# A change to a kernel

A Trainium2 kernel in raw Bass. Each change is traced through the code before it is run; then its result is given, and at the end why.

## The inputs

From the reference program:

~~~python
kernel_name = 'mk_adj_resnorm_d2_adj_r2_7dd7e8'
~~~

The reference program's inputs, by name, type and shape:

~~~text
x: float32 [64, 128, 128]
adj: float32 [64, 128, 128]
nodemask: float32 [64, 128]
L0_gnn_W1: float32 [5, 128, 256]
L0_gnn_b1: float32 [5, 256]
L0_gnn_W2: float32 [5, 256, 128]
L0_gnn_b2: float32 [5, 128]
L0_gnn_fusion_w: float32 [5]
L1_gnn_weight: float32 [5, 128, 128]
L1_gnn_w_ih: float32 [384, 128]
L1_gnn_w_hh: float32 [384, 128]
L1_gnn_b_ih: float32 [384]
L1_gnn_b_hh: float32 [384]
~~~

## The kernel

This version passes the check below. Parts that the changes do not touch are left out, as marked.

~~~python
import concourse.bass as bass
from concourse import mybir
from contextlib import ExitStack
B, N, D = 64, 128, 128
GROUPS = [list(range(25)), [0, 1, 2, 3, 4, 5, 6, 7, 8], [0, 9, 10, 11, 12, 13, 14],
          [6, 7, 8, 12, 13, 14], [3, 4, 5, 9, 10, 11]]
NG = len(GROUPS)
FN = 25
NP = 32
PACK = 128 // NP
HID = 256
HC = HID // 128
LAYERS = 5
GATES = 3 * D
EPS = 1e-5
CB = 16
CHUNKS = B // CB
SB = 4
SLOTS = CB // SB
COLS = SB * N
WINDOWS = LAYERS * SLOTS * CHUNKS
PER = LAYERS * SLOTS
TILES = [(0, 4, b) for b in range(0, CB, 4)] + [(1, 8, 0), (1, 8, 8)] + [(g, 16, 0) for g in (2, 3, 4)]
NT = len(TILES)
ROWS = [len(GROUPS[g]) * k for g, k, _ in TILES]
TA = [t for t in range(NT) if TILES[t][0] == 0]
TB = [t for t in range(NT) if TILES[t][0] != 0]
OFF = {}
for half in (TA, TB):
# ... lines 30 to 33 left out
COLS_A, COLS_B = sum(ROWS[t] for t in TA), sum(ROWS[t] for t in TB)
def runs(nodes):
    out = []
    for i, v in enumerate(nodes):
        if out and v == out[-1][1] + out[-1][2]:
            out[-1][2] += 1
        else:
            out.append([i, v, 1])
    return [tuple(r) for r in out]
def visit_of(k):
    return (k // PER) * SLOTS + k % SLOTS
def layer_of(k):
    return (k % PER) // SLOTS
class Window:
    def __init__(self, k):
        self.k, self.sg, self.i, self.l, self.slot = k, k // PER, k % PER, layer_of(k), k % SLOTS
        self.prev, self.old = (k - 1) % SLOTS, (k - 2) % SLOTS
        self.turn = None if k < 1 else "step" if layer_of(k - 1) < LAYERS - 1 else "leave"
        self.out = None if k < 2 else "step" if layer_of(k - 2) < LAYERS - 1 else "leave"
        coming = visit_of(k + 2) if k + 2 < WINDOWS else B // SB
        self.enter = coming if layer_of(k + 2) == 0 and coming < B // SB else None
        self.feed = self.out == "step" or self.enter is not None
        self.left = visit_of(k - 2) if self.out == "leave" else None
        self.turned = None if self.out != "step" else (k - 2) // PER * (PER - SLOTS) + (k - 2) % PER
class Plan:
    ADJ, Y, HA, HB, SA, SB, OA, OB, GATHER, BACK, REST = 2, 3, 4, 5, 6, 7, 7, 8, 9, 10, (12, 13)
    DEGREES, POWER, SCALED, SPREAD = 8, 10, 11, 12
    ONES = {2: 0, 5: 1, 11: 2, 13: 3}
# ... lines 62 to 65 left out
HALVES = (range(SB // 2), range(SB // 2, SB))
EVERY = range(SB)
def made(k):
    return SLOTS + 1 if k == SLOTS - 1 else SLOTS if k == SLOTS else k + 1
def adjacency_in(c):
    return Plan.Y if c == 1 else Plan.ADJ
def next_chunk(w):
    return w.sg + 1 if w.sg + 1 < CHUNKS else None
def stats1(w):
    c = next_chunk(w)
    return None if c is None or w.i not in Plan.STATS1 else c * SLOTS + Plan.STATS1[w.i]
def apply1(w):
    c = w.sg if w.i < 2 else w.sg + 1
    return [] if c == 0 or c >= CHUNKS else [(c * SLOTS + j, HALVES[h]) for j, h in Plan.APPLY1.get(w.i, [])]
def stats2(w):
    return None if w.sg == 0 or w.i not in Plan.STATS2 else (w.sg - 1) * SLOTS + Plan.STATS2[w.i]
def apply2(w):
    return [] if w.sg == 0 else [((w.sg - 1) * SLOTS + j, HALVES[h]) for j, h in Plan.APPLY2.get(w.i, [])]
ALL_WINDOWS = [Window(k) for k in range(WINDOWS)]
def build(nc, x, adj, nodemask, W1, b1, W2, b2, fusion_w, weight, w_ih, w_hh, b_ih, b_hh, out):
    f32, f32r = mybir.dt.float32, mybir.dt.float32r
    ALU, ACT, AX = mybir.AluOpType, mybir.ActivationFunctionType, mybir.AxisListType
    ctx = ExitStack()
    with ctx:
        ctx.enter_context(nc.allow_non_contiguous_dma(reason="small rows of the adjacency"))
        def sb(name, shape, dt=f32):
            return ctx.enter_context(nc.sbuf_tensor(name, shape, dt))
        def sem(name):
            return ctx.enter_context(nc.semaphore(name))
        xn = sb("xn", [128, B, D])
# ... lines 96 to 104 left out
        cg = sb("cg", [128, 2, COLS])
        ng = sb("ng", [128, 2, COLS])
        dg = sb("dg", [128, 2, COLS])
        wh = sb("wh", [128, 2, GATES], f32r)
        wf = sb("wf", [128, LAYERS, 2, GATES], f32r)
        ident = sb("ident", [128, 128])
        w1 = sb("w1", [128, NG, HID])
        w2 = sb("w2", [128, NG, HC, D])
        rows = sb("rows", [NG * HC + NG + 6, 128])
        biasc = sb("biasc", [128, NG * HC + NG + 6])
        maskr = sb("maskr", [B, N])
        maskc = sb("maskc", [128, B])
        gb = sb("gb", [128, 2])
        fw = sb("fw", [128, NG])
        fmx = sb("fmx", [128, 1])
        spare = sb("spare", [128, 1])
        euler = sb("euler", [128, NG])
        fsum = sb("fsum", [128, 1])
        fb2 = sb("fb2", [128, NG])
        ac = sb("ac", [128, CHUNKS, NT, FN])
        member = sb("member", [128, NT, FN])
        unit = sb("unit", [128, NT, FN])
        ksel = {k: sb(f"ksel{k}", [128, k]) for k in (4, 8, 16)}
        am = sb("am", [128, NT, FN])
        deg = sb("deg", [128, NT])
        safe = sb("safe", [128, NT])
        zero = sb("zero", [128, NT])
        dinv = sb("dinv", [128, CHUNKS, NT])
        minus_half = sb("minus_half", [128, NT])
        xt = sb("xt", [128, NT, D])
        s2 = sb("s2", [128, NT, D])
        bda = sb("bda", [128, COLS_A])
        bdb = sb("bdb", [128, COLS_B])
        na = sb("na", [128, COLS_A])
        nb = sb("nb", [128, COLS_B])
        ya = sb("ya", [128, COLS_A])
        yb = sb("yb", [128, COLS_B])
# ... lines 142 to 152 left out
        st2, ag2 = sb("st2", [128, SLOTS, SB, 6]), sb("ag2", [128, SLOTS, SB, 2])
        rs2, nm2 = sb("rs2", [128, SLOTS, SB]), sb("nm2", [128, SLOTS, SB])
        P = [ctx.enter_context(nc.psum_tensor(f"p{i}", [128, 512], f32)) for i in range(8)]
        PR, PH, PZ, PI, PT, PG, PL, PM = P
        WF_BANKS = (3, 4, 6, 7, 3)
        ALONE = dict(adj=(P[0], P[2]), y=(P[5], P[4]), ha=(P[0], P[2]), hb=(P[5], P[3]), s=(P[4], P[1], P[0]),
                     o=(P[2], P[5]))
        BACK0 = (P[4], P[1], P[7], P[2])
        SHARED = dict(adj=(PL, PM), y=(PL, PM), ha=(PL, PM), hb=(PL, PM), s=(PL, PM, PL), o=(PM, PL), f=PM)
        def banks(c):
            return SHARED if c else ALONE
        def b1c(g, c):
            return biasc[:, g * HC + c:g * HC + c + 1]
        BI = NG * HC + NG
        bin_, bhn = biasc[:, BI + 2:BI + 3], biasc[:, BI + 5:BI + 6]
        wir_in, whr_in, fw_in, w_in, mask_in, wl_in, w1_in, w2_in, xt_in, xta_in, xt_pool_in, xa_in = map(sem, (
            "wir_in", "whr_in", "fw_in", "w_in", "mask_in", "wl_in", "w1_in", "w2_in", "xt_in", "xta_in", "xt_pool_in", "xa_in"))
        x0_in, a0_in = [sem(f"x0_in{h}") for h in range(2)], [sem(f"a0_in{h}") for h in range(2)]
        ac_in = [sem(f"ac{c}_in") for c in range(CHUNKS)]
        ac_act_in = sem("ac_act_in")
        ac_pool_in = [sem(f"ac{c}_pool_in") for c in range(2)]
        wit_ok, wlt_ok, table_ok, sub_ok, f0_ps, x0_ok, a0_ok = map(sem, (
            "wit_ok", "wlt_ok", "table_ok", "sub_ok", "f0_ps", "x0_ok", "a0_ok"))
        ident_ok, ac_zero, dve_c, pool_c, exp_ok = map(sem, ("ident_ok", "ac_zero", "dve_c", "pool_c", "exp_ok"))
        prep_t, prep_a, prep_f, prep_hi, prep_lo, fw_ok, b_ok = map(sem, (
            "prep_t", "prep_a", "prep_f", "prep_hi", "prep_lo", "fw_ok", "b_ok"))
        prep_c, deg_ok, pow_ok, am_ok, bda_ok, bdb_ok = map(sem, ("prep_c", "deg_ok", "pow_ok", "am_ok", "bda_ok", "bdb_ok"))
        t_ps, y_ps, h_ps, s_ps, o_ps, f_ps = map(sem, ("t_ps", "y_ps", "h_ps", "s_ps", "o_ps", "f_ps"))
        na_ok, nb_ok, ya_ok, yb_ok, ha_ok, hb0_ok, hb1_ok, sa_ok, sb_ok, oa_ok, ob_ok, x_ok, a_ok = map(sem, (
            "na_ok", "nb_ok", "ya_ok", "yb_ok", "ha_ok", "hb0_ok", "hb1_ok", "sa_ok", "sb_ok", "oa_ok", "ob_ok", "x_ok", "a_ok"))
        r_ps, i_ps, z_ps, T_ps, X_ps, F_ps, G_ps = map(sem, ("r_ps", "i_ps", "z_ps", "T_ps", "X_ps", "F_ps", "G_ps"))
        r_ok, z_ok, n_ok, t1_ok, c_ok, d_ok, e_ok, h_ok = map(sem, ("r_ok", "z_ok", "n_ok", "t1_ok", "c_ok", "d_ok", "e_ok", "h_ok"))
        hi_ok, lo_ok, nat_ok, ghi_ok, glo_ok = map(sem, ("hi_ok", "lo_ok", "nat_ok", "ghi_ok", "glo_ok"))
        bn1, ln1_st, ln1_rs, ln1_ok, sum_ok, bn2, ln2_st, ln2_rs, ln2_ok, out_ok = map(sem, (
            "bn1", "ln1_st", "ln1_rs", "ln1_ok", "sum_ok", "bn2", "ln2_st", "ln2_rs", "ln2_ok", "out_ok"))
        gathered, dev1, dev2, ln1_dve, ln1_pool, hT_ok = map(sem, (
            "gathered", "dev1", "dev2", "ln1_dve", "ln1_pool", "hT_ok"))
        block = ctx.enter_context(nc.Block())
        def tile_rows(dram, c, t):
            g, k, b0 = TILES[t]
            for i, v, n in runs(GROUPS[g]):
                yield i * k, n * k, dram[c * CB + b0:c * CB + b0 + k, v:v + n, :].rearrange("k n d -> n k d")
        def load_adj_rows(eng, c, tiles, done):
            for t in tiles:
                for r0, n, src in tile_rows(adj, c, t):
                    eng.dma_start(ac[r0:r0 + n, c, t, :], src[:, :, 0:FN]).then_inc(done, 16)
        def load_x_rows(eng, c, tiles, done):
            for t in tiles:
                for r0, n, src in tile_rows(x, c, t):
                    eng.dma_start(xt[r0:r0 + n, t, :], src).then_inc(done, 16)
        def load_half(eng, dst, src, b, done):
            eng.dma_start(dst[:, b:b + CB // 2, :], src[b:b + CB // 2, :, :].rearrange("b n d -> n b d")).then_inc(done, 16)
        def load_chunk(eng, c):
            for dst, src in ((xn, x), (an, adj)):
                for b in (c * CB, c * CB + CB // 2):
                    load_half(eng, dst, src, b, xa_in)
        def group_cols(g):
            mine = [t for t in TB if TILES[t][0] == g]
            return OFF[mine[0]], OFF[mine[-1]] + ROWS[mine[-1]]
        def n_runs(tiles):
            return sum(len(runs(GROUPS[TILES[t][0]])) for t in tiles)
        SP_ADJ, ACT_ADJ, POOL_ADJ = TB[0:2] + TB[3:4] + TA[0:1], TB[2:3] + TA[1:2], TB[4:5] + TA[2:4]
        SP_ADJ1, POOL_ADJ1 = TA, TB
        XT_SP, XT_POOL = TB[0:3], TB[3:5]
        def gather_parts():
            rows_ = fused[:].rearrange("p (b n) -> p b n", n=NP)
            def cols(g):
                a, b = group_cols(g)
                return part[:, a:b]
            yield 1, 0, (rows_[:, :, 0:9].rearrange("p (t k) n -> p t k n", t=2),
                         cols(1).rearrange("p (t n k) -> p t k n", t=2, n=9))
# ... lines 224 to 229 left out
        ADDS = 5
        @block.sync
        def _(sp):
            sp.wait_ge(ac_zero, 1)
            load_adj_rows(sp, 0, SP_ADJ, ac_in[0])
            load_x_rows(sp, 0, TA, xta_in)
            load_x_rows(sp, 0, XT_SP, xt_in)
            sp.dma_start(w2[:], W2.rearrange("g (c h) d -> h g c d", c=HC)).then_inc(w2_in, 16)
            sp.wait_ge(ac_zero, 2)
            load_adj_rows(sp, 1, SP_ADJ1, ac_in[1])
            for h in range(2):
                load_half(sp, xn, x, h * CB // 2, x0_in[h])
                load_half(sp, an, adj, h * CB // 2, a0_in[h])
            sp.wait_ge(y_ps, 2)
            load_x_rows(sp, 1, range(NT), xt_in)
            for c in range(1, CHUNKS):
                if c >= 2:
                    sp.wait_ge(xa_in, 64 * (c - 1))
                load_chunk(sp, c)
                if c >= 2:
                    load_adj_rows(sp, c, range(NT), ac_in[c])
            def leave(visit):
                sp.wait_ge(ln2_ok, visit + 1)
                b = visit * SB
                sp.dma_start(out[b:b + SB, :, :].rearrange("b n d -> n b d"), xn[:, b:b + SB, :]).then_inc(out_ok, 16)
            for c in range(2, CHUNKS):
                sp.wait_ge(y_ps, 2 * c)
                load_x_rows(sp, c, range(NT), xt_in)
                if c == 3:
                    for slot in range(SLOTS):
                        leave(slot)
            for visit in range(SLOTS, B // SB):
                leave(visit)
            sp.wait_ge(out_ok, 16 * (B // SB))
        def counter(eng, signal):
            n = [0]
            def link(ins):
                n[0] += 1
                ins.then_inc(signal, 1)
                eng.wait_ge(signal, n[0])
            return link
        @block.gpsimd
        def _(pool):
            link = counter(pool, pool_c)
            nc.gpsimd.memset(ac[:, 0], 0.0).then_inc(ac_zero, 1)
            link(nc.gpsimd.memset(ident[:], 0.0))
            nc.gpsimd.affine_select(out=ident[:], in_=ident[:], compare_op=ALU.not_equal, fill=1.0, base=0,
                                    pattern=[[-1, 128]], channel_multiplier=1).then_inc(ident_ok, 1)
            load_adj_rows(pool, 0, POOL_ADJ, ac_pool_in[0])
            nc.gpsimd.memset(euler[:], 2.718281828459045)
            link(nc.gpsimd.memset(minus_half[:], -0.5))
            pool.dma_start(fw[:], fusion_w.partition_broadcast(128)).then_inc(fw_in, 16)
            load_x_rows(pool, 0, XT_POOL, xt_pool_in)
            def power(c):
                pool.wait_ge(deg_ok, c + 1)
                for some in (slice(0, len(TA)), slice(len(TA), NT)) if c == 0 else (slice(0, NT),):
                    nc.gpsimd.tensor_tensor(dinv[:, c, some], safe[:, some], minus_half[:, some], ALU.pow).then_inc(pow_ok, 1)
            def spread(c):
                pool.wait_ge(am_ok, c + 1)
                if c:
                    pool.wait_ge(t_ps, 2 * c)
                    a_t = am[0:ROWS[0], 0:4, :]
                    d = bda[0:ROWS[0], :].rearrange("p (a m k) -> p a m k", a=4, k=4)
                    nc.gpsimd.tensor_tensor(d, a_t.unsqueeze(3).to_broadcast([ROWS[0], 4, FN, 4]),
                                            ksel[4][0:ROWS[0], :].unsqueeze(1).unsqueeze(1).to_broadcast([ROWS[0], 4, FN, 4]),
                                            ALU.mult).then_inc(bda_ok, 1)
                for t0, nt, pieces in ((4, 2, [(0, 0, 1, 9)]), (6, 1, [(0, 0, 1, 1), (1, 9, 1, 6)]),
                                       (7, 1, [(0, 6, 2, 3)]), (8, 1, [(0, 3, 2, 3)])):
                    k, r, o = TILES[t0][1], ROWS[t0], OFF[t0]
                    a_t = am[0:r, t0:t0 + nt, :]
                    for i, v, s, n in pieces:
                        src = a_t[:, :, v:v + n] if s == 1 else a_t[:, 0, v:v + 12].rearrange("p (s m) -> p s m", s=2)[:, :, 0:n]
                        a = nt * s
                        d = bdb[0:r, o + i * k:o + i * k + a * n * k].rearrange("p (a m k) -> p a m k", a=a, k=k)
                        last = nc.gpsimd.tensor_tensor(
                            d, src.unsqueeze(3).to_broadcast([r, a, n, k]),
                            ksel[k][0:r, :].unsqueeze(1).unsqueeze(1).to_broadcast([r, a, n, k]), ALU.mult)
                    last.then_inc(bdb_ok, 1)
            def ones(visit):
                if visit < SLOTS:
                    pool.wait_ge(a0_in[visit // 2], 16)
                else:
                    pool.wait_ge(xa_in, 64 * (visit // SLOTS))
                ab = an[:, visit * SB:(visit + 1) * SB, :]
                nc.gpsimd.tensor_scalar(ab, ab, 0.0, 0.0, ALU.is_equal, ALU.is_equal).then_inc(a_ok, 1)
            def gather(c):
                pool.wait_ge(oa_ok, c + 1)
                for g, done, (into, these) in gather_parts():
                    pool.wait_ge(ob_ok, (NG - 1) * c + g)
                    if done:
                        pool.wait_ge(gathered, ADDS * c + done)
                    nc.gpsimd.tensor_tensor(into, into, these, ALU.add).then_inc(gathered, 1)
            def norm1(visit):
                o = visit % SLOTS
                pool.wait_ge(ln1_rs, visit + 1)
                for q in HALVES[1]:
                    xq = xn[:, visit * SB + q, :]
                    last = nc.gpsimd.tensor_scalar(xq, xq, rs1[:, o, q:q + 1], nm1[:, o, q:q + 1], ALU.mult, ALU.add)
                last.then_inc(ln1_pool, 1)
            def deviation(ag, rs, nm, done, visit):
                nc.gpsimd.tensor_scalar(rs, ag[:, :, 1], EPS, 1.0, ALU.add, ALU.mult).then_inc(done, 1)
                nc.gpsimd.tensor_scalar(nm, ag[:, :, 0], -1.0, 0.0, ALU.mult, ALU.add).then_inc(done, 1)
                pool.wait_ge(done, 3 * visit + 1)
                nc.gpsimd.tensor_tensor(rs, rs, minus_half[:, 0:SB], ALU.pow).then_inc(done, 1)
                pool.wait_ge(done, 3 * visit + 3)
                return nc.gpsimd.tensor_tensor(nm, nm, rs, ALU.mult)
            def deviation1(visit):
                pool.wait_ge(ln1_st, visit + 1)
                o = visit % SLOTS
                deviation(ag1[:, o], rs1[:, o], nm1[:, o], dev1, visit).then_inc(ln1_rs, 1)
            def deviation2(visit):
                pool.wait_ge(ln2_st, visit + 1)
                o = visit % SLOTS
                deviation(ag2[:, o], rs2[:, o], nm2[:, o], dev2, visit).then_inc(ln2_rs, 1)
            power(0)
            spread(0)
            nc.gpsimd.memset(ac[:, 1:], 0.0).then_inc(ac_zero, 1)
            link(nc.gpsimd.memset(fused[:], 0.0))
            load_adj_rows(pool, 1, POOL_ADJ1, ac_pool_in[1])
            pool.dma_start(maskr[:], nodemask).then_inc(mask_in, 16)
            pool.wait_ge(sub_ok, 1)
            nc.gpsimd.tensor_tensor(fw[:], euler[:], fw[:], ALU.pow).then_inc(exp_ok, 1)
            ones(2)
            deviation1(0)
            deviation1(1)
            norm1(1)
            ones(3)
            deviation1(2)
            norm1(2)
            power(1)
            for w in ALL_WINDOWS:
                c = next_chunk(w)
                if c is not None and w.i == Plan.GATHER:
                    gather(c)
                pool.wait_ge(n_ok, w.k + 1)
                nc.gpsimd.tensor_tensor(dg[:, w.k % 2, :], hT[:, w.slot, :], ng[:, w.k % 2, :], ALU.subtract).then_inc(d_ok, 1)
                if w.k == 0:
                    deviation1(3)
                    norm1(3)
                if w.k == 1:
                    spread(1)
                if stats1(w) is not None:
                    deviation1(stats1(w))
                if stats2(w) is not None:
                    deviation2(stats2(w))
                if c is not None and w.i in Plan.ONES:
                    ones(c * SLOTS + Plan.ONES[w.i])
                if w.sg + 2 < CHUNKS and w.i == Plan.POWER:
                    power(w.sg + 2)
                if w.sg + 2 < CHUNKS and w.i == Plan.SPREAD:
                    spread(w.sg + 2)
            for visit in range((CHUNKS - 1) * SLOTS, B // SB):
                deviation2(visit)
        @block.scalar
        def _(act):
            act.dma_start(wir, w_ih.rearrange("(c e) d -> e c d", c=3)).then_inc(wir_in, 16)
            act.wait_ge(ac_zero, 1)
            load_adj_rows(act, 0, ACT_ADJ, ac_act_in)
            act.dma_start(wl, weight.rearrange("l c e -> c l e")).then_inc(wl_in, 16)
            act.dma_start(whr, w_hh.rearrange("(c e) d -> e c d", c=3)).then_inc(whr_in, 16)
            def load_rows(r0, src):
                act.dma_start(rows[r0:r0 + src.shape[0], :], src).then_inc(w_in, 16)
            def high_weights(l):
                act.wait_ge(prep_f, l + 1)
                nc.scalar.copy(wf[:, l, 0, :], P[WF_BANKS[l]][:, 0:GATES]).then_inc(prep_hi, 1)
            def adjacency(c):
                act.wait_ge(t_ps, 2 * c + 1)
                bank = banks(c)["adj"][0]
                for t in TA:
                    r, o = ROWS[t], OFF[t]
                    nc.scalar.activation(na[0:r, o:o + r], bank[0:r, o:o + r], ACT.Identity,
                                         scale=dinv[0:r, c, t:t + 1]).then_inc(na_ok, 1)
            def neighbours(c):
                act.wait_ge(y_ps, 2 * c + 1)
                nc.scalar.copy(ya[:], banks(c)["y"][0][:, 0:COLS_A]).then_inc(ya_ok, 1)
            def hidden_a(c):
                for h in range(HC):
                    act.wait_ge(h_ps, 4 * c + 1 + h)
                    nc.scalar.activation(ha[:, h, :], banks(c)["ha"][h][:, 0:COLS_A], ACT.Relu, bias=b1c(0, h)).then_inc(ha_ok, 1)
            def hidden_b1(c):
                act.wait_ge(h_ps, 4 * c + 4)
                for g in range(1, NG):
                    a, b = group_cols(g)
                    last = nc.scalar.activation(hb[:, 1, a:b], banks(c)["hb"][1][:, a:b], ACT.Relu, bias=b1c(g, 1))
                last.then_inc(hb1_ok, 1)
            def second_a(c):
                act.wait_ge(s_ps, 3 * c + 1)
                nc.scalar.copy(s2[0:ROWS[0], 0:4, :],
                               banks(c)["s"][0][0:ROWS[0], :].rearrange("p (t d) -> p t d", t=4)).then_inc(sa_ok, 1)
            def output_a(c):
                act.wait_ge(o_ps, 2 * c + 1)
                nc.scalar.activation(fused[:].rearrange("p (t k n) -> p t k n", k=PACK, n=NP)[:, :, :, 0:FN],
                                     banks(c)["o"][0][:, 0:COLS_A].rearrange("p (t n k) -> p t k n", t=4, n=FN),
                                     ACT.Relu, bias=fb2[:, 0:1], scale=fw[:, 0:1]).then_inc(oa_ok, 1)
            def output_b(c):
                act.wait_ge(o_ps, 2 * c + 2)
                for g in range(1, NG):
                    a, b = group_cols(g)
                    nc.scalar.activation(part[:, a:b], banks(c)["o"][1][:, a:b], ACT.Relu, bias=fb2[:, g:g + 1],
                                         scale=fw[:, g:g + 1]).then_inc(ob_ok, 1)
            def norm1(visit, some=EVERY):
                o = visit % SLOTS
                if 0 in some:
                    act.wait_ge(ln1_rs, visit + 1)
                for q in some:
                    xq = xn[:, visit * SB + q, :]
                    last = nc.scalar.activation(xq, xq, ACT.Identity, bias=nm1[:, o, q:q + 1], scale=rs1[:, o, q:q + 1])
                if SB - 1 in some or visit < SLOTS:
                    last.then_inc(ln1_ok, 1)
            def norm2(visit, some=EVERY):
                o = visit % SLOTS
                if 0 in some:
                    act.wait_ge(ln2_rs, visit + 1)
                for q in some:
                    yq = xn[:, visit * SB + q, :]
                    last = nc.scalar.activation(yq, yq, ACT.Identity, bias=nm2[:, o, q:q + 1], scale=rs2[:, o, q:q + 1])
                if SB - 1 in some:
                    last.then_inc(ln2_ok, 1)
            act.wait_ge(table_ok, 1)
            nc.scalar.activation(spare[:], spare[:], ACT.Sigmoid)
            act.wait_ge(prep_t, 1)
            nc.scalar.copy(wit, P[0][:, 0:GATES]).then_inc(wit_ok, 1)
            act.wait_ge(prep_t, 2)
            nc.scalar.copy(wlt[:, 0:4, :], P[2][:].rearrange("p (l d) -> p l d", l=4))
            nc.scalar.copy(wlt[:, 4, :], P[3][:, GATES:512]).then_inc(wlt_ok, 1)
            act.dma_start(w1[:], W1.rearrange("g d h -> d g h")).then_inc(w1_in, 16)
            high_weights(0)
            load_rows(0, b1.rearrange("g (c h) -> (g c) h", c=HC))
            load_rows(NG * HC, b2)
            high_weights(1)
            load_rows(NG * HC + NG, b_ih.rearrange("(c h) -> c h", h=128))
            load_rows(NG * HC + NG + 3, b_hh.rearrange("(c h) -> c h", h=128))
            high_weights(2)
            high_weights(3)
            adjacency(0)
# ... lines 465 to 478 left out
            def high_state(visit, bank):
                act.wait_ge(X_ps, visit + 1)
                nc.scalar.copy(hhi[:, visit % SLOTS, :], bank[:]).then_inc(hi_ok, 1)
            def state(visit, bank):
                if visit < SLOTS:
                    act.wait_ge(lo_ok, made(visit))
                else:
                    act.wait_ge(X_ps, visit + 1)
                nc.scalar.copy(hT[:, visit % SLOTS, :], bank[:]).then_inc(hT_ok, 1)
            def aggregated(m, bank):
                act.wait_ge(G_ps, m + 1)
                nc.scalar.copy(ghi[:, m % SLOTS, :], bank[:]).then_inc(ghi_ok, 1)
# ... lines 491 to 496 left out
            for w in ALL_WINDOWS:
# ... lines 498 to 521 left out
                act.wait_ge(r_ps, k + 1)
                nc.scalar.activation(rg[:, p, :], PR[:], ACT.Sigmoid, bias=gb[:, 0:1]).then_inc(r_ok, 1)
                for visit, some in apply1(w):
                    norm1(visit, some)
# ... lines 526 to 533 left out
                if k in (1, 2):
                    state(k + 1, PL)
                act.wait_ge(z_ps, k + 1)
                nc.scalar.activation(zg[:, p, :], PZ[:], ACT.Sigmoid, bias=gb[:, 1:2]).then_inc(z_ok, 1)
                if k == 0:
                    aggregated(1, PT)
                act.wait_ge(c_ok, k + 1)
                nc.scalar.activation(ng[:, p, :], cg[:, p, :], ACT.Tanh, bias=bin_).then_inc(n_ok, 1)
                if k == 1:
                    aggregated(2, PG)
                    norm1(3, HALVES[0])
                if k == 2:
                    aggregated(3, PT)
                if w.feed and k >= 2:
                    aggregated(k + 2, PG)
                if w.turn == "step":
                    act.wait_ge(h_ok, k)
                    nc.scalar.copy(hhi[:, w.prev, :], hT[:, w.prev, :]).then_inc(hi_ok, 1)
            for visit in range((CHUNKS - 1) * SLOTS, B // SB):
                norm2(visit)
        @block.vector
        def _(dve):
            link = counter(dve, dve_c)
            TT, TS, STT = nc.vector.tensor_tensor, nc.vector.tensor_scalar, nc.vector.scalar_tensor_tensor
            nc.vector.memset(spare[:], 0.0).then_inc(table_ok, 1)
            link(nc.vector.memset(member[:], 0.0))
            link(nc.vector.memset(unit[:], 0.0))
            dve.wait_ge(ident_ok, 1)
            for t, (g, k, _) in enumerate(TILES):
                for i, v, n in runs(GROUPS[g]):
                    nc.vector.memset(member[:, t, v:v + n], 1.0)
                    nc.vector.reduce_sum(unit[:, t, v:v + n],
                                         ident[:, i * k:(i + n) * k].rearrange("p (n k) -> p n k", k=k), AX.X)
            for k in ksel:
                last = nc.vector.reduce_sum(ksel[k][:], ident[:].rearrange("p (n k) -> p k n", k=k), AX.X)
            link(last)
            def degrees(c):
                if c:
                    dve.wait_ge(bda_ok, len(TA) + c - 1)
                    dve.wait_ge(bdb_ok, 4 * c)
                if c == 0:
                    dve.wait_ge(ac_in[c], 16 * n_runs(SP_ADJ))
                    dve.wait_ge(ac_act_in, 16 * n_runs(ACT_ADJ))
                    dve.wait_ge(ac_pool_in[c], 16 * n_runs(POOL_ADJ))
                elif c == 1:
                    dve.wait_ge(ac_in[c], 16 * n_runs(SP_ADJ1))
                    dve.wait_ge(ac_pool_in[c], 16 * n_runs(POOL_ADJ1))
                else:
                    dve.wait_ge(ac_in[c], 16 * n_runs(range(NT)))
                flat = am[:].rearrange("p t m -> p (t m)")
                TT(flat, ac[:, c].rearrange("p t m -> p (t m)"), member[:].rearrange("p t m -> p (t m)"),
                   ALU.mult).then_inc(prep_c, 1)
                dve.wait_ge(prep_c, 5 * c - (c > 0) + 1)
                TT(flat, flat, unit[:].rearrange("p t m -> p (t m)"), ALU.add).then_inc(prep_c, 1)
                dve.wait_ge(prep_c, 5 * c - (c > 0) + 2)
                nc.vector.reduce_sum(deg[:], am[:], AX.X).then_inc(prep_c, 1)
                dve.wait_ge(prep_c, 5 * c - (c > 0) + 3)
                STT(safe[:], deg[:], 0.0, deg[:], ALU.is_equal, ALU.add).then_inc(deg_ok, 1)
                TS(zero[:], deg[:], 0.0, None, ALU.not_equal).then_inc(prep_c, 1)
            def scaled(c):
                dve.wait_ge(pow_ok, c + 2)
                dve.wait_ge(prep_c, 5 * c - (c > 0) + 4)
                TT(dinv[:, c, :], dinv[:, c, :], zero[:], ALU.mult).then_inc(prep_c, 1)
                dve.wait_ge(prep_c, 5 * c - (c > 0) + 5)
                TT(am[:], am[:], dinv[:, c, :].unsqueeze(2).to_broadcast(am[:].shape), ALU.mult).then_inc(am_ok, 1)
            def scaled_part(tiles):
                part_ = slice(tiles[0], tiles[-1] + 1)
                dve.wait_ge(pow_ok, 1 if tiles is TA else 2)
                dve.wait_ge(prep_c, 4)
                link(TT(dinv[:, 0, part_], dinv[:, 0, part_], zero[:, part_], ALU.mult))
                if tiles is TB:
                    TT(am[:, part_, :], am[:, part_, :], dinv[:, 0, part_].unsqueeze(2).to_broadcast(am[:, part_, :].shape),
                       ALU.mult).then_inc(am_ok, 1)
            def spread(t):
                k, r, o = TILES[t][1], ROWS[t], OFF[t]
                STT(bda[0:r, o:o + r].rearrange("p (m k) -> p m k", k=k),
                    am[0:r, t, :].unsqueeze(2).to_broadcast([r, FN, k]), dinv[0:r, 0, t:t + 1],
                    ksel[k][0:r, :].unsqueeze(1).to_broadcast([r, FN, k]), ALU.mult, ALU.mult).then_inc(bda_ok, 1)
            def adjacency(c):
                dve.wait_ge(t_ps, 2 * c + 2)
                for t in TB:
                    r, o = ROWS[t], OFF[t]
                    TS(nb[0:r, o:o + r], banks(c)["adj"][1][0:r, o:o + r], dinv[0:r, c, t:t + 1], None,
                       ALU.mult).then_inc(nb_ok, 1)
            def neighbours(c):
                dve.wait_ge(y_ps, 2 * c + 2)
                nc.vector.tensor_copy(yb[:], banks(c)["y"][1][:, 0:COLS_B]).then_inc(yb_ok, 1)
            def hidden_b0(c):
                dve.wait_ge(h_ps, 4 * c + 3)
                for g in range(1, NG):
                    a, b = group_cols(g)
                    last = TS(hb[:, 0, a:b], banks(c)["hb"][0][:, a:b], b1c(g, 0), 0.0, ALU.add, ALU.max)
                last.then_inc(hb0_ok, 1)
            def second_b1(c):
                dve.wait_ge(s_ps, 3 * c + 2)
                nc.vector.tensor_copy(s2[0:ROWS[4], 4:6, :], banks(c)["s"][1][0:ROWS[4], 0:256].rearrange("p (t d) -> p t d", t=2)).then_inc(sb_ok, 1)
            def second_b2(c):
                dve.wait_ge(s_ps, 3 * c + 3)
                bank = banks(c)["s"][2]
                nc.vector.tensor_copy(s2[0:ROWS[6], 6, :], bank[0:ROWS[6], 0:128])
                nc.vector.tensor_copy(s2[0:ROWS[7], 7:9, :], bank[0:ROWS[7], 128:384].rearrange("p (t d) -> p t d", t=2)).then_inc(sb_ok, 1)
            def gather(c):
                dve.wait_ge(oa_ok, c + 1)
                for g, done, (into, these) in gather_parts():
                    dve.wait_ge(ob_ok, (NG - 1) * c + g)
                    if done:
                        dve.wait_ge(gathered, ADDS * c + done)
                    TT(into, into, these, ALU.add).then_inc(gathered, 1)
            def add_visit(visit):
                dve.wait_ge(x0_in[visit // 2], 16)
                dve.wait_ge(f0_ps, visit + 1)
                xv = xn[0:FN, visit * SB:(visit + 1) * SB, :].rearrange("p b d -> p (b d)")
                TT(xv, xv, BACK0[visit][0:FN, :], ALU.add).then_inc(x0_ok, 1)
            def ones(visit):
                dve.wait_ge(a0_in[visit // 2], 16)
                ab = an[:, visit * SB:(visit + 1) * SB, :]
                TS(ab, ab, 0.0, 0.0, ALU.is_equal, ALU.is_equal).then_inc(a0_ok, 1)
            def add(c, first, some=range(PACK)):
                dve.wait_ge(xa_in, 64 * c)
                dve.wait_ge(f_ps, c)
                lo, hi = (0, 1) if first else (1, CB // PACK)
                xc = xn[0:FN, c * CB:(c + 1) * CB, :].rearrange("p (t k) d -> p t k d", k=PACK)
                for q in some:
                    rows_q = banks(c)["f"][q * NP:q * NP + FN, :].rearrange("p (t d) -> p t d", d=D)
                    TT(xc[:, lo:hi, q, :], xc[:, lo:hi, q, :], rows_q[:, lo:hi, :], ALU.add).then_inc(x_ok, 1)
            def norm1(visit):
                o = visit % SLOTS
# ... lines 661 to 671 left out
            def low_weights(l):
                dve.wait_ge(prep_hi, l + 1 if l < 4 else l + 2)
                TT(wf[:, l, 1, :], P[WF_BANKS[l]][:, 0:GATES], wf[:, l, 0, :], ALU.subtract).then_inc(prep_lo, 1)
            def half_norm1(visit, some):
                o = visit % SLOTS
                dve.wait_ge(ln1_rs, visit + 1)
                for q in some:
                    xq = xn[:, visit * SB + q, :]
                    last = TS(xq, xq, rs1[:, o, q:q + 1], nm1[:, o, q:q + 1], ALU.mult, ALU.add)
                last.then_inc(ln1_dve, 1)
            def lo_state(m, source=None):
                dve.wait_ge(hi_ok, made(m))
                TT(hlo[:, m % SLOTS, :], hT[:, m % SLOTS, :] if source is None else source[:], hhi[:, m % SLOTS, :],
                   ALU.subtract).then_inc(lo_ok, 1)
            def lo_neighbours(m, bank):
                dve.wait_ge(ghi_ok, m + 1)
                TT(glo[:, m % SLOTS, :], bank[:], ghi[:, m % SLOTS, :], ALU.subtract).then_inc(glo_ok, 1)
            def end_step(k, s):
                p = (k - 1) % 2
                dve.wait_ge(d_ok, k)
                TT(dg[:, p, :], zg[:, p, :], dg[:, p, :], ALU.mult).then_inc(e_ok, 1)
                dve.wait_ge(e_ok, k)
                TT(hT[:, s, :], ng[:, p, :], dg[:, p, :], ALU.add).then_inc(h_ok, 1)
            def leave(visit, bank):
                dve.wait_ge(F_ps, visit + 1)
                for q in EVERY:
                    b = visit * SB + q
                    last = STT(xn[:, b, :], bank[:, q * D:(q + 1) * D], maskc[:, b:b + 1], xn[:, b, :], ALU.mult, ALU.add)
                last.then_inc(sum_ok, 1)
            def norm2(visit):
                o = visit % SLOTS
                dve.wait_ge(sum_ok, visit + 1)
                for q in EVERY:
                    last = nc.vector.bn_stats(st2[:, o, q, :], xn[:, visit * SB + q, :])
                last.then_inc(bn2, 1)
                dve.wait_ge(bn2, visit + 1)
                for q in EVERY:
                    last = nc.vector.bn_aggr(ag2[:, o, q, :], st2[:, o, q, :])
                last.then_inc(ln2_st, 1)
            degrees(0)
            low_weights(0)
            scaled_part(TA)
            spread(0)
            spread(1)
            scaled_part(TB)
            spread(2)
            spread(3)
            low_weights(1)
            adjacency(0)
            neighbours(0)
            dve.wait_ge(prep_hi, 5)
            TT(wh[:, 1, :], P[1][:, 0:GATES], wh[:, 0, :], ALU.subtract).then_inc(prep_lo, 1)
            dve.wait_ge(fw_in, 16)
            link(nc.vector.tensor_reduce(fmx[:], fw[:], AX.X, ALU.max, negate=True))
            TS(fw[:], fw[:], fmx[:], None, ALU.add).then_inc(sub_ok, 1)
            hidden_b0(0)
            low_weights(2)
            second_b1(0)
# ... lines 730 to 735 left out
            TT(gb[:], biasc[:, BI:BI + 2], biasc[:, BI + 3:BI + 5], ALU.add)
            TT(fb2[:], biasc[:, NG * HC:BI], fw[:], ALU.mult).then_inc(b_ok, 1)
            low_weights(3)
            gather(0)
# ... lines 740 to 755 left out
            for w in ALL_WINDOWS:
# ... lines 757 to 785 left out
                dve.wait_ge(r_ok, k + 1)
                STT(cg[:, p, :], PH[:], bhn, rg[:, p, :], ALU.add, ALU.mult).then_inc(t1_ok, 1)
                dve.wait_ge(i_ps, k + 1)
                dve.wait_ge(t1_ok, k + 1)
                TT(cg[:, p, :], cg[:, p, :], PI[:], ALU.add).then_inc(c_ok, 1)
                if w.turn:
                    end_step(k, w.prev)
                if k == 0:
                    lo_neighbours(1, PT)
                    norm1(3)
                if k == 1:
                    lo_neighbours(2, PG)
                    scaled(1)
                if k == 2:
                    lo_neighbours(3, PT)
                if k >= 2 and w.enter is not None:
                    lo_state(k + 2)
                if k >= 2 and w.feed:
                    lo_neighbours(k + 2, PG)
                if w.sg + 2 < CHUNKS and w.i == Plan.SCALED:
                    scaled(w.sg + 2)
            final = B // SB - 1
            norm2(final - 3)
            leave(final - 1, PT)
            norm2(final - 2)
            end_step(WINDOWS, SLOTS - 1)
            norm2(final - 1)
            leave(final, PL)
            norm2(final)
        @block.tensor
        def _(pe):
            MM, TR = nc.tensor.matmul, nc.tensor.transpose
            pe.wait_ge(ident_ok, 1)
            def fused_weights(l):
                MM(P[WF_BANKS[l]][:, 0:GATES], wlt[:, l, :], wit, start=True, stop=True).then_inc(prep_f, 1)
            def turn_adjacency(c, t):
                half, bd, bank = (0, bda, banks(c)["adj"][0]) if t in TA else (1, bdb, banks(c)["adj"][1])
                r, o = ROWS[t], OFF[t]
                return TR(bank[0:r, o:o + r], bd[0:r, o:o + r], ident[0:r, 0:r])
            def adjacency(c):
                pe.wait_ge(bda_ok, len(TA) + c)
                for t in TA:
                    last = turn_adjacency(c, t)
                last.then_inc(t_ps, 1)
                pe.wait_ge(bdb_ok, 4 * c + 4)
                for t in TB:
                    last = turn_adjacency(c, t)
                last.then_inc(t_ps, 1)
# ... lines 834 to 852 left out
            def neighbours(c):
# ... lines 854 to 856 left out
                for half, nn, bank, ready in ((TA, na, banks(c)["y"][0], na_ok), (TB, nb, banks(c)["y"][1], nb_ok)):
# ... lines 858 to 861 left out
                    if c:
                        pe.wait_ge(ready, len(half) * (c + 1))
                    for i, t in enumerate(half):
                        if c == 0:
# ... lines 866 to 869 left out
            def hidden_a(c):
                pe.wait_ge(ya_ok, c + 1)
                if c:
                    pe.wait_ge(yb_ok, c + 1)
                for h in range(HC):
                    MM(banks(c)["ha"][h][:, 0:COLS_A], w1[:, 0, h * 128:(h + 1) * 128], ya[:], start=True, stop=True).then_inc(h_ps, 1)
            def hidden_b(c):
                pe.wait_ge(yb_ok, c + 1)
                for h in range(HC):
                    if c:
                        pe.wait_ge(ha_ok, HC * c + h + 1)
                    for g in range(1, NG):
                        a, b = group_cols(g)
                        last = MM(banks(c)["hb"][h][:, a:b], w1[:, g, h * 128:(h + 1) * 128], yb[:, a:b], start=True, stop=True)
                    last.then_inc(h_ps, 1)
            def times_w2(tiles, hid, bank):
                for i, t in enumerate(tiles):
                    g, r, o = TILES[t][0], ROWS[t], OFF[t]
                    for h in range(HC):
                        last = MM(bank[0:r, i * D:(i + 1) * D], hid[:, h, o:o + r], w2[:, g, h, :],
                                  start=(h == 0), stop=(h == HC - 1))
                last.then_inc(s_ps, 1)
            def second_a(c):
                pe.wait_ge(ha_ok, HC * (c + 1))
                if c:
                    pe.wait_ge(hb0_ok, c + 1)
                times_w2(TA, ha, banks(c)["s"][0])
            def second_b1(c):
                pe.wait_ge(hb0_ok, c + 1)
                pe.wait_ge(hb1_ok, c + 1)
                times_w2(TB[0:2], hb, banks(c)["s"][1])
            def second_b2(c):
                if c:
                    pe.wait_ge(sa_ok, c + 1)
                times_w2(TB[2:5], hb, banks(c)["s"][2])
            def output_a(c):
                pe.wait_ge(sa_ok, c + 1)
                if c:
                    pe.wait_ge(sb_ok, 2 * c + 1)
                for t in TA:
                    r, o = ROWS[t], OFF[t]
                    last = MM(banks(c)["o"][0][:, o:o + r], s2[0:r, t, :], na[0:r, o:o + r], start=True, stop=True)
                last.then_inc(o_ps, 1)
            def output_b(c):
                pe.wait_ge(sb_ok, 2 * c + 2)
                for t in TB:
                    r, o = ROWS[t], OFF[t]
                    last = MM(banks(c)["o"][1][:, o:o + r], s2[0:r, t, :], nb[0:r, o:o + r], start=True, stop=True)
                last.then_inc(o_ps, 1)
            def back(c):
                pe.wait_ge(gathered, ADDS * (c + 1))
                for t in range(CB // PACK):
                    last = TR(banks(c)["f"][:, t * D:(t + 1) * D], fused[:, t * 128:(t + 1) * 128], ident[:])
                last.then_inc(f_ps, 1)
            def stay_warm(n, bank):
                for _ in range(n):
                    TR(bank[:, 0:128], ident[:], ident[:])
            def back_visit(visit):
                for q in range(SB):
                    b = visit * SB + q
                    last = TR(BACK0[visit][0:FN, q * D:(q + 1) * D], fused[:, b * NP:b * NP + FN], ident[:])
                last.then_inc(f0_ps, 1)
# ... lines 932 to 968 left out
            stay_warm(8, P[4])
            pe.wait_ge(gathered, ADDS)
            for visit in range(SLOTS):
                back_visit(visit)
# ... lines 973 to 975 left out
            def turn(bank, src):
                for q in range(SB):
                    last = TR(bank[:, q * 128:(q + 1) * 128], src(q), ident[:])
                return last
            def aggregate(m, bank, src):
                b = visit_of(m) * SB
                for q in range(SB):
                    last = MM(bank[:, q * N:(q + 1) * N], src(q), an[:, b + q, :], start=True, stop=True)
                last.then_inc(G_ps, 1)
            def product(bank, w, g, xhi, xlo, start, stop):
                cols = slice(g * D, (g + 1) * D)
                MM(bank[:], w[:, 0, cols], xhi, start=start, stop=False)
                MM(bank[:], w[:, 0, cols], xlo, start=False, stop=False)
                return MM(bank[:], w[:, 1, cols], xhi, start=False, stop=stop)
            def entering(visit):
                return lambda q: xn[:, visit * SB + q, :]
            def enter(visit, bank):
                pe.wait_ge(ln1_ok, visit + 1)
                if visit in (1, 2, 3):
                    pe.wait_ge(ln1_pool, visit)
                if visit == 0:
                    pe.wait_ge(ln1_dve, 1)
                turn(bank, entering(visit)).then_inc(X_ps, 1)
            enter(0, PL)
            pe.wait_ge(a0_ok, 1)
            aggregate(0, PG, entering(0))
            for w in ALL_WINDOWS:
# ... lines 1003 to 1023 left out
                if c is not None:
                    if w.i == Plan.ADJ and c > 1:
                        pe.wait_ge(hi_ok, k + 2)
                        pe.wait_ge(hT_ok, SLOTS * c)
                        pe.wait_ge(x_ok, 2 * PACK * (c - 1))
                        adjacency(c)
# ... lines 1030 to 1048 left out
                if k in (1, 2):
                    pe.wait_ge(hT_ok, 2 * k - 1)
                    enter(k + 1, PL)
                if k == 3:
# ... lines 1053 to 1058 left out
                if w.enter is not None and k >= 2:
                    pe.wait_ge(ob_ok, (NG - 1) * (w.enter // SLOTS + 1))
                    pe.wait_ge(hi_ok, k + 2)
                    pe.wait_ge(hT_ok, w.enter)
                    enter(w.enter, PL)
                pe.wait_ge(ghi_ok, k + 1)
# ... lines 1065 to 1092 left out
                if k == adjacency_in(1) - 1:
                    pe.wait_ge(hT_ok, SLOTS)
                    adjacency(1)
            for k, bank in ((WINDOWS - 2, PT), (WINDOWS - 1, PL)):
# ... lines 1097 to 1100 left out
_INS = ["x", "adj", "nodemask", "L0_gnn_W1", "L0_gnn_b1", "L0_gnn_W2", "L0_gnn_b2", "L0_gnn_fusion_w",
        "L1_gnn_weight", "L1_gnn_w_ih", "L1_gnn_w_hh", "L1_gnn_b_ih", "L1_gnn_b_hh"]
def kernel(**inputs):
# ... lines 1104 to 1109 left out
    for name in _INS:
        a = _np.ascontiguousarray(inputs[name])
        arrays[f"in_{name}_dram"] = a
        args.append(nc.dram_tensor(f"in_{name}_dram", a.shape, _mybir.dt.from_np(a.dtype), kind="ExternalInput").ap())
    args.append(nc.dram_tensor("out_0_dram", (B, N, D), _mybir.dt.float32, kind="ExternalOutput").ap())
# ... lines 1115 to 1118 left out
~~~

## The check

Each version is built for the chip and then run in the instruction-level simulator with its race detector on. The run must end, and the outputs must be finite and agree with the reference within bounds. A version can fail by a data race, a semaphore race, a deadlock, NaN or inf, wrong values, a read of memory that it has not written, or a refusal by the build. The simulator fills memory that was never written with NaN and refuses most reads of bytes that still belong to an earlier tile.

## Change 1, to the kernel above

~~~diff
--- before.py
+++ after.py
@@ -120,6 +120,8 @@
         spare = sb("spare", [128, 1])
         euler = sb("euler", [128, NG])
         fsum = sb("fsum", [128, 1])
+        eps = sb("eps", [128, 1])
+        sd = sb("sd", [128, SB])
         fb2 = sb("fb2", [128, NG])
         ac = sb("ac", [128, CHUNKS, NT, FN])
         member = sb("member", [128, NT, FN])
@@ -185,8 +187,10 @@
         hi_ok, lo_ok, nat_ok, ghi_ok, glo_ok = map(sem, ("hi_ok", "lo_ok", "nat_ok", "ghi_ok", "glo_ok"))
         bn1, ln1_st, ln1_rs, ln1_ok, sum_ok, bn2, ln2_st, ln2_rs, ln2_ok, out_ok = map(sem, (
             "bn1", "ln1_st", "ln1_rs", "ln1_ok", "sum_ok", "bn2", "ln2_st", "ln2_rs", "ln2_ok", "out_ok"))
-        gathered, dev1, dev2, ln1_dve, ln1_pool, hT_ok = map(sem, (
-            "gathered", "dev1", "dev2", "ln1_dve", "ln1_pool", "hT_ok"))
+        gathered, dev1, dev2, ln1_dve, ln1_pool, hT_ok, ln2_dve = map(sem, (
+            "gathered", "dev1", "dev2", "ln1_dve", "ln1_pool", "hT_ok", "ln2_dve"))
+        eps_ok, sd_ok = sem("eps_ok"), sem("sd_ok")
+        inv_ok = sem("inv_ok")
         block = ctx.enter_context(nc.Block())
         def tile_rows(dram, c, t):
             g, k, b0 = TILES[t]
@@ -202,6 +206,9 @@
                     eng.dma_start(xt[r0:r0 + n, t, :], src).then_inc(done, 16)
         def load_half(eng, dst, src, b, done):
             eng.dma_start(dst[:, b:b + CB // 2, :], src[b:b + CB // 2, :, :].rearrange("b n d -> n b d")).then_inc(done, 16)
+        def store_half(eng, half):
+            b = B - SB + half * (SB // 2)
+            eng.dma_start(out[b:b + SB // 2, :, :].rearrange("b n d -> n b d"), xn[:, b:b + SB // 2, :]).then_inc(out_ok, 16)
         def load_chunk(eng, c):
             for dst, src in ((xn, x), (an, adj)):
                 for b in (c * CB, c * CB + CB // 2):
@@ -258,9 +265,11 @@
                 if c == 3:
                     for slot in range(SLOTS):
                         leave(slot)
-            for visit in range(SLOTS, B // SB):
+            for visit in range(SLOTS, B // SB - 1):
                 leave(visit)
-            sp.wait_ge(out_ok, 16 * (B // SB))
+            sp.wait_ge(ln2_dve, 1)
+            store_half(sp, 1)
+            sp.wait_ge(out_ok, 16 * (B // SB + 1))
         def counter(eng, signal):
             n = [0]
             def link(ins):
@@ -361,6 +370,8 @@
                 c = next_chunk(w)
                 if c is not None and w.i == Plan.GATHER:
                     gather(c)
+                if w.k == WINDOWS - 1:
+                    deviation2((CHUNKS - 1) * SLOTS)
                 pool.wait_ge(n_ok, w.k + 1)
                 nc.gpsimd.tensor_tensor(dg[:, w.k % 2, :], hT[:, w.slot, :], ng[:, w.k % 2, :], ALU.subtract).then_inc(d_ok, 1)
                 if w.k == 0:
@@ -378,7 +389,7 @@
                     power(w.sg + 2)
                 if w.sg + 2 < CHUNKS and w.i == Plan.SPREAD:
                     spread(w.sg + 2)
-            for visit in range((CHUNKS - 1) * SLOTS, B // SB):
+            for visit in range((CHUNKS - 1) * SLOTS + 1, B // SB - 1):
                 deviation2(visit)
         @block.scalar
         def _(act):
@@ -443,7 +454,7 @@
                 for q in some:
                     yq = xn[:, visit * SB + q, :]
                     last = nc.scalar.activation(yq, yq, ACT.Identity, bias=nm2[:, o, q:q + 1], scale=rs2[:, o, q:q + 1])
-                if SB - 1 in some:
+                if SB - 1 in some or visit == B // SB - 1:
                     last.then_inc(ln2_ok, 1)
             act.wait_ge(table_ok, 1)
             nc.scalar.activation(spare[:], spare[:], ACT.Sigmoid)
@@ -549,13 +560,23 @@
                 if w.turn == "step":
                     act.wait_ge(h_ok, k)
                     nc.scalar.copy(hhi[:, w.prev, :], hT[:, w.prev, :]).then_inc(hi_ok, 1)
-            for visit in range((CHUNKS - 1) * SLOTS, B // SB):
-                norm2(visit)
+            final = B // SB - 1
+            norm2(final - 3)
+            act.wait_ge(eps_ok, 1)
+            nc.scalar.activation(spare[:], spare[:], ACT.Sqrt)
+            norm2(final - 2)
+            act.wait_ge(ln2_st, final + 1)
+            nc.scalar.activation(sd[:], ag2[:, final % SLOTS, :, 1], ACT.Sqrt, bias=eps[:, 0:1]).then_inc(sd_ok, 1)
+            norm2(final - 1)
+            norm2(final, HALVES[0])
+            act.wait_ge(ln2_ok, B // SB)
+            store_half(act, 0)
         @block.vector
         def _(dve):
             link = counter(dve, dve_c)
             TT, TS, STT = nc.vector.tensor_tensor, nc.vector.tensor_scalar, nc.vector.scalar_tensor_tensor
             nc.vector.memset(spare[:], 0.0).then_inc(table_ok, 1)
+            nc.vector.memset(eps[:], EPS).then_inc(eps_ok, 1)
             link(nc.vector.memset(member[:], 0.0))
             link(nc.vector.memset(unit[:], 0.0))
             dve.wait_ge(ident_ok, 1)
@@ -708,6 +729,7 @@
                 for q in EVERY:
                     last = nc.vector.bn_aggr(ag2[:, o, q, :], st2[:, o, q, :])
                 last.then_inc(ln2_st, 1)
+            final = B // SB - 1
             degrees(0)
             low_weights(0)
             scaled_part(TA)
@@ -804,14 +826,24 @@
                     lo_neighbours(k + 2, PG)
                 if w.sg + 2 < CHUNKS and w.i == Plan.SCALED:
                     scaled(w.sg + 2)
-            final = B // SB - 1
-            norm2(final - 3)
+                if k == WINDOWS - 2:
+                    norm2(final - 3)
+            norm2(final - 2)
             leave(final - 1, PT)
-            norm2(final - 2)
             end_step(WINDOWS, SLOTS - 1)
             norm2(final - 1)
             leave(final, PL)
             norm2(final)
+            o = final % SLOTS
+            dve.wait_ge(sd_ok, 1)
+            nc.vector.reciprocal(rs2[:, o, :], sd[:]).then_inc(inv_ok, 1)
+            dve.wait_ge(inv_ok, 1)
+            STT(nm2[:, o, :], ag2[:, o, :, 0], -1.0, rs2[:, o, :], ALU.mult, ALU.mult).then_inc(ln2_rs, 1)
+            dve.wait_ge(ln2_rs, final + 1)
+            for q in HALVES[1]:
+                yq = xn[:, final * SB + q, :]
+                last = TS(yq, yq, rs2[:, o, q:q + 1], nm2[:, o, q:q + 1], ALU.mult, ALU.add)
+            last.then_inc(ln2_dve, 1)
         @block.tensor
         def _(pe):
             MM, TR = nc.tensor.matmul, nc.tensor.transpose
~~~

### Trace

1. The diff, hunk by hunk.
 - Adds SBUF `eps` [128,1] and `sd` [128,4].
 - Adds semaphores `ln2_dve`, `eps_ok`, `sd_ok`, `inv_ok`.
 - Adds `store_half`, storing batches 60-61 or 62-63 on `out_ok`.
 - SP leaves visits 4..14, then stores half 1 after `ln2_dve`; final wait 16*17.
 - Pool runs `deviation2(12)` before the `n_ok` wait at k=79; the tail loop covers 13 and 14 only.
 - ACT `norm2` increments `ln2_ok` for the last visit even with half the columns.
 - ACT tail: norm2(12), dummy Sqrt, norm2(13), Sqrt into `sd`, norm2(14), half of norm2(15), store of half 0.
 - DVE memsets `eps`, and `final` moves up.
 - DVE norm2(12) moves to the end of window 78; norm2(13) precedes leave(14).
 - DVE makes rs2/nm2 slot 3, increments `ln2_rs`, and normalises columns 62-63.

2. Do the output counts close? SP stores visits 0..14, which is 15 DMAs, plus `store_half(sp, 1)` and `store_half(act, 0)`: 17 DMAs, 272 in all. The wait is 16*(16+1)=272. `b = B - SB + half*2` gives 60 and 62. The stored ranges cover 60..63 once each.

3. Does `ln2_ok` reach 16? ACT makes all its increments. Visits 0..14 increment through `SB - 1 in some`; visit 15 with HALVES[0]=(0,1) increments through the new `visit == B // SB - 1`. `apply2` in sg=3 yields at most visit 11, so visit 15 occurs only in the tail. The total is 16, and ACT waits for 16 before storing columns 60-61. SP's wait of 15 for visit 14 follows the same single-engine order.

4. Can Pool stall at k=79? `deviation2(12)` waits `ln2_st >= 13`. DVE issues norm2(12) at the end of window 78. It needs `sum_ok >= 13`, from leave(12), and `w.left` is 12 at k=78 because `visit_of(76)`=12. The place of that leave is in left-out lines. DVE in window 78 needs `d_ok` 78, which Pool made in window 77. Pool's window 78 has no dependence on this norm2. No cycle appears in the printed lines.

5. Are the Pool counts of `dev2` intact? Visit 12 waits `3*12+1`=37 and 39; visits 13 and 14 wait 40/42 and 43/45. Visits 0..14 stay in order and nothing else touches `dev2`, so visit 15's omission leaves no waiter behind.

6. Are the new operands written first and legal? `eps` is memset to 1e-5 by DVE, and ACT waits `eps_ok >= 1`. `spare` holds sigmoid(0)=0.5 from ACT itself; ACT is strict FIFO, and many waits on values derived from later ACT results (for instance `c_ok`) lie between. The Sqrt result is finite. `sd` is sqrt(var+1e-5), positive. Its input `ag2[:, 3, :, 1]` is guarded by `ln2_st >= 16`, the increment after the last `bn_aggr`. All of these are fp32 in SBUF, at partition 0. The Trainium skill states that ACTIVATE takes a [128,1] bias and that Sqrt lives in a separate set whose load the back end places, so the set switch costs time only.

7. Are DVE's own chains ordered? `reciprocal` waits `sd_ok`; the STT waits `inv_ok >= 1`; the TS pair waits `ln2_rs >= 16`. Total `ln2_rs` increments are 15 from Pool (visits 0..14) and 1 from DVE, so DVE's wait of 16 requires all of them. The formulas agree: rs = 1/sqrt(var+eps), nm = -mean*rs. Columns 62-63 belong to DVE and 60-61 to ACT, disjoint.

8. Does the mixed `ln2_rs` keep its meaning at ACT? The waiters in the tail are norm2(12): 13, norm2(13): 14, norm2(14): 15, norm2(15): 16. Before the change, Pool alone raised the count in order. Now the last increment is DVE's `STT(nm2[:, o, :], ...).then_inc(ln2_rs, 1)`. Is Pool's increment for visit 14 ordered before it?
 - What DVE waits on before the STT: `F_ps` 16, `sum_ok`, `bn2`, `sd_ok`, `inv_ok`.
 - `sd_ok` comes from ACT after norm2(13), whose wait was `ln2_rs >= 14`. That brings in Pool's visit 13 and no more.
 - ACT's Sqrt into `sd` also waits `ln2_st >= 16`, made by DVE.
 - DVE's last wait on Pool is `end_step(80)`, `d_ok >= 80`. Pool makes that in window 79, before `deviation2(13)` and `deviation2(14)`.
 - `F_ps` comes from PE; its final lines are partly left out, but Pool's `deviation2(14)` increments only `dev2` and `ln2_rs`. No printed PE line waits on either, and PE's work needs fused weights and states, not statistics.

9. Values on a bad schedule: Pool has done visits 0..13, count 14, and `deviation2(14)` is slow across its four dependent operations. DVE has finished norm2(14), leave(15) and norm2(15); ACT has made `sd`; DVE's STT raises the count to 15. ACT then passes `ln2_rs >= 15` in norm2(14) and reads `rs2[:, 2]` and `nm2[:, 2]` while Pool may still be writing them. The normal schedule has Pool's fifteenth increment first. So two unordered increments from different engines can meet the wait for 15. The same gap leaves the rs2/nm2 slot-2 accesses unordered in principle.

10. Could the wait of 14 be met wrongly too? DVE's increment follows `sd_ok`, which ACT issues after norm2(13), so no. The wait of 16 needs every increment. Only the wait of 15 is exposed.

11. The remaining places: moving norm2(13) before `leave(final - 1, PT)` touches st2/ag2 slot 1 and columns 52..55, against xn columns 56..59, so they are disjoint. norm2(12) writes ag2 slot 0, last read by Pool for visit 8; the STATS2 table is left out, though Pool's per-window `d_ok` separates windows. The new tensors hold 20 bytes a partition.

12. Weighing: counts, stores and values hold on the likely schedule, so neither deadlock nor wrong numbers is expected. The firm fault is the shared `ln2_rs`: Pool's visit-14 increment and DVE's visit-15 increment have no order, and ACT's wait for 15 accepts either. The race detector is expected to report this as a semaphore race, with the slot-2 data race its consequence.

Verdict before the run: it fails with a semaphore race (chance of passing: 7 in 100).

### Result

The version failed with a semaphore race.

~~~text
SemaphoreRace: DVE (I-3696) increments semaphore 194:ln2_rs from 15 to 16 and is not ordered after Activation (I-1960)'s wait for it >= 15, which can be met by Pool (I-714) (incremented it to 15) and also by this update: on hardware the wait may pass after either.
~~~

## Trying a fix

Step 8 found it: Pool's I-714, likely `deviation2(14)`, raises `ln2_rs` to 15, and DVE's I-3696, the STT on `nm2`, can do so first for ACT's I-1960, waiting for 15. DVE has to wait for Pool's fifteenth increment before adding its own.

~~~diff
--- before.py
+++ after.py
@@ -839,4 +839,5 @@
             nc.vector.reciprocal(rs2[:, o, :], sd[:]).then_inc(inv_ok, 1)
             dve.wait_ge(inv_ok, 1)
+            dve.wait_ge(ln2_rs, final)
             STT(nm2[:, o, :], ag2[:, o, :, 0], -1.0, rs2[:, o, :], ALU.mult, ALU.mult).then_inc(ln2_rs, 1)
             dve.wait_ge(ln2_rs, final + 1)
~~~

The STT's increment now follows all fifteen of Pool's, so ACT's waits for 13, 14 and 15 can be met only by Pool. Pool's last increment needs `ln2_st >= 15`, which DVE makes in `norm2(final - 1)`, earlier in its program, so no cycle arises. No count or space changes. The remaining risk is a second fault in left-out lines around the moved `norm2(final - 3)`; it looks small. Chance of passing: 91 in 100.

The patched version passed the check.

The run confirms that the added wait lets this version pass; it was not run on a chip. The patch cures the fault: Pool's fifteenth increment now precedes DVE's. It gives up only the chance for the STT to run ahead of `deviation2(14)`, since DVE's next wait, `final + 1`, already needed every increment. No printed line shows another place to mend: `ln2_ok` has ACT alone, and `out_ok` is awaited once, for all 17 stores.

## Why change 1 failed

The rule comes from the message: a wait that a second, unordered update can also meet is a race. An increment that the wait does not count is safe when it is ordered after the wait, or after the increments that the wait counts. Before the change Pool made all 16 increments in order. By the message and the code a chip could be harmed: visit 14 could be scaled wrongly. Not run.

The trace in hindsight. The verdict before the run was right. Steps 8, 9 and 10 decided it and hold. Step 4 rested on the left-out place of `leave` for visit 12, and step 11 on the left-out `STATS2` table. The message shows Pool's increment of `ln2_rs` to 15, which comes after its `deviation2` of visit 12 in the last window, so step 4's stall did not occur in that run. The slot-2 data race of step 9 was not reported. The patched version does not have it, since there the wait for 15 can be met by Pool's increments alone.

To carry over. When a change moves the last increment of a counting semaphore to another engine, check each lower wait on it: the new increment must be ordered after that wait or after the increments that the wait counts, or it needs its own semaphore.
